# A change to a kernel

A Trainium2 kernel in Tile for eight cores. Each change is traced through the code before it is run; then its result is given, and at the end why.

## The reference

~~~python
import numpy as np
import jax
import jax.numpy as jnp
def _softmax(x, axis=-1):
    return jax.nn.softmax(x, axis=axis)
def _gelu(x):
    return jax.nn.gelu(x, approximate=True)
def _silu(x):
    return jax.nn.silu(x)
def _sigmoid(x):
    return jax.nn.sigmoid(x)
def _layernorm(x, axis=-1, eps=1e-05):
    m = jnp.mean(x, axis=axis, keepdims=True)
    v = jnp.var(x, axis=axis, keepdims=True)
    return (x - m) / jnp.sqrt(v + eps)
def _scatter_add(tgt, idx, src, axis=0):
    return tgt.at[idx].add(src)
def _segment_sum(src, seg, n):
    return jax.ops.segment_sum(src, seg, n)
kernel_name = 'mk_seq_postln_d1_jaxref_r8_cc7ee3'
def setup_float32(seed: int=0):
    np.random.seed(seed)
    _w = jnp.asarray
    def _L0_attn_setup():
        import jax, jax.numpy as jnp
        import numpy as np
        EMBED_DIM = 128
        NUM_HEADS = 16
        HEAD_DIM = EMBED_DIM // NUM_HEADS
        WL_CHANNELS = 16
        BATCH = 1
        SEQ = 128
        KERR = 2.7e-18 * 1000000.0
        SCALE = 1.0 / np.sqrt(HEAD_DIM)
        W_INIT = 0.02
        key = jax.random.key(0)
        ks = jax.random.split(key, 7)
        x = jax.random.normal(ks[0], (BATCH, SEQ, EMBED_DIM), dtype=jnp.float32)
        Wq = jax.random.normal(ks[1], (EMBED_DIM, EMBED_DIM), dtype=jnp.float32) * W_INIT
        Wk = jax.random.normal(ks[2], (EMBED_DIM, EMBED_DIM), dtype=jnp.float32) * W_INIT
        Wv = jax.random.normal(ks[3], (EMBED_DIM, EMBED_DIM), dtype=jnp.float32) * W_INIT
        Wo = jax.random.normal(ks[4], (EMBED_DIM, EMBED_DIM), dtype=jnp.float32) * W_INIT
        bq = jnp.zeros((EMBED_DIM,), jnp.float32)
        bk = jnp.zeros((EMBED_DIM,), jnp.float32)
        bv = jnp.zeros((EMBED_DIM,), jnp.float32)
        bo = jnp.zeros((EMBED_DIM,), jnp.float32)
        phase_modulators = jax.random.normal(ks[5], (WL_CHANNELS, NUM_HEADS), dtype=jnp.float32)
        interference_weights = jnp.ones((WL_CHANNELS,), jnp.float32)
        return {'x': x, 'Wq': Wq, 'bq': bq, 'Wk': Wk, 'bk': bk, 'Wv': Wv, 'bv': bv, 'Wo': Wo, 'bo': bo, 'phase_modulators': phase_modulators, 'interference_weights': interference_weights}
    _L0_attn_in = _L0_attn_setup()
    def _L0_ffn_setup():
        import jax, jax.numpy as jnp
        import numpy as np
        TOP_K = 2
        key = jax.random.key(0)
        ks = jax.random.split(key, 5)
        B, T, D, F, E = (2, 256, 128, 512, 8)
        x = jax.random.normal(ks[0], (B, T, D), dtype=jnp.float32)
        router_w = jax.random.normal(ks[1], (D, E + 1), dtype=jnp.float32) * 0.02
        router_b = jax.random.normal(ks[2], (E + 1,), dtype=jnp.float32) * 0.02
        w1 = jax.random.normal(ks[3], (E, D, F), dtype=jnp.float32) * 0.02
        w2 = jax.random.normal(ks[4], (E, F, D), dtype=jnp.float32) * 0.02
        return {'x': x, 'router_w': router_w, 'router_b': router_b, 'w1': w1, 'w2': w2}
    _L0_ffn_in = _L0_ffn_setup()
    _d = {'L0_attn_x': _L0_attn_in['x'], 'L0_attn_Wq': _L0_attn_in['Wq'], 'L0_attn_bq': _L0_attn_in['bq'], 'L0_attn_Wk': _L0_attn_in['Wk'], 'L0_attn_bk': _L0_attn_in['bk'], 'L0_attn_Wv': _L0_attn_in['Wv'], 'L0_attn_bv': _L0_attn_in['bv'], 'L0_attn_Wo': _L0_attn_in['Wo'], 'L0_attn_bo': _L0_attn_in['bo'], 'L0_attn_phase_modulators': _L0_attn_in['phase_modulators'], 'L0_attn_interference_weights': _L0_attn_in['interference_weights'], 'L0_ffn_router_w': _L0_ffn_in['router_w'], 'L0_ffn_router_b': _L0_ffn_in['router_b'], 'L0_ffn_w1': _L0_ffn_in['w1'], 'L0_ffn_w2': _L0_ffn_in['w2']}
    _x0 = _d['L0_attn_x']
    _d['L0_attn_x'] = jax.random.normal(jax.random.fold_in(jax.random.key(0), 1), (4, 1024, 128), dtype=_x0.dtype)
    del _x0
    return _d
def reference_float32(L0_attn_x, L0_attn_Wq, L0_attn_bq, L0_attn_Wk, L0_attn_bk, L0_attn_Wv, L0_attn_bv, L0_attn_Wo, L0_attn_bo, L0_attn_phase_modulators, L0_attn_interference_weights, L0_ffn_router_w, L0_ffn_router_b, L0_ffn_w1, L0_ffn_w2):
    def _L0_attn_ref(x, Wq, bq, Wk, bk, Wv, bv, Wo, bo, phase_modulators, interference_weights):
        import jax, jax.numpy as jnp
        import numpy as np
        EMBED_DIM = 128
        NUM_HEADS = 16
        HEAD_DIM = EMBED_DIM // NUM_HEADS
        WL_CHANNELS = 16
        BATCH = 1
        SEQ = 128
        KERR = 2.7e-18 * 1000000.0
        SCALE = 1.0 / np.sqrt(HEAD_DIM)
        W_INIT = 0.02
        B, S, E = x.shape
        H, D = (NUM_HEADS, HEAD_DIM)
        def proj(W, b):
            y = jnp.einsum('bse,ef->bsf', x, W) + b
            return y.reshape(B, S, H, D).transpose(0, 2, 1, 3)
        Q = proj(Wq, bq)
        K = proj(Wk, bk)
        V = proj(Wv, bv)
        cos_pm = jnp.cos(phase_modulators)
        def wl_step(acc, wl):
            cpm, iw = wl
            m = cpm[None, :, None, None]
            Qw = Q * m
            Kw = K * m
            scores = jnp.einsum('bhqd,bhkd->bhqk', Qw, Kw) * SCALE
            scores = scores * jnp.cos(KERR * scores * scores)
            attn = jax.nn.softmax(scores, axis=-1)
            out = jnp.einsum('bhqk,bhkd->bhqd', attn, V)
            return (acc + out * iw, None)
        acc0 = jnp.zeros((B, H, S, D), x.dtype)
        acc, _ = jax.lax.scan(wl_step, acc0, (cos_pm, interference_weights))
        combined = acc / WL_CHANNELS
        combined = combined.transpose(0, 2, 1, 3).reshape(B, S, E)
        return jnp.einsum('bse,ef->bsf', combined, Wo) + bo
    def _L0_ffn_ref(x, router_w, router_b, w1, w2):
        import jax, jax.numpy as jnp
        import numpy as np
        TOP_K = 2
        E = w1.shape[0]
        logits = x @ router_w + router_b
        probs = jax.nn.softmax(logits, axis=-1)
        top_v, top_i = jax.lax.top_k(probs, TOP_K)
        gates = jnp.sum(jax.nn.one_hot(top_i, E + 1, dtype=x.dtype) * top_v[..., None], axis=-2)
        h = jax.nn.gelu(jnp.einsum('btd,edf->ebtf', x, w1), approximate=False)
        y = jnp.einsum('ebtf,efd->ebtd', h, w2)
        out = jnp.einsum('bte,ebtd->btd', gates[..., :E], y) + gates[..., E:] * x
        return out
    x = L0_attn_x
    x = _layernorm(x + _L0_attn_ref(x, L0_attn_Wq, L0_attn_bq, L0_attn_Wk, L0_attn_bk, L0_attn_Wv, L0_attn_bv, L0_attn_Wo, L0_attn_bo, L0_attn_phase_modulators, L0_attn_interference_weights), axis=-1)
    x = _layernorm(x + _L0_ffn_ref(x, L0_ffn_router_w, L0_ffn_router_b, L0_ffn_w1, L0_ffn_w2), axis=-1)
    return x
_drawn_inputs = setup_float32
def setup_float32(seed=0):
    import zlib
    import numpy as np
    out = dict(_drawn_inputs(seed))
    spreads = {'L0_attn_bq': (0.0, 0.8),
     'L0_attn_bk': (0.0, 0.8),
     'L0_attn_bv': (0.0, 0.375),
     'L0_attn_bo': (0.0, 0.1),
     'L0_attn_interference_weights': (1.0, 0.6)}
    factors = {'L0_attn_Wq': 8.0,
     'L0_attn_Wk': 8.0,
     'L0_attn_Wv': 8.0,
     'L0_attn_Wo': 2.925,
     'L0_attn_phase_modulators': 8.0,
     'L0_ffn_router_w': 6.429,
     'L0_ffn_router_b': 8.0,
     'L0_ffn_w1': 5.623,
     'L0_ffn_w2': 5.541}
    for name, (base, spread) in spreads.items():
        noise = np.random.default_rng([zlib.crc32(name.encode()), seed]).standard_normal(out[name].shape)
        drawn = base * np.exp(spread * noise) if base else spread * noise
        out[name] = jnp.asarray(drawn.astype(out[name].dtype))
    for name, factor in factors.items():
        out[name] = (out[name] * factor).astype(out[name].dtype)
    return out
def setup_inputs():
    return {k: jnp.asarray(v).astype(jnp.bfloat16) for k, v in setup_float32(0).items()}
def reference(**inputs):
    out = reference_float32(**{k: v.astype(jnp.float32) for k, v in inputs.items()})
    return jax.tree.map(lambda v: v.astype(jnp.bfloat16), out)
~~~

## The kernel

This version passes the check below. Parts that the changes do not touch are left out, as marked.

~~~python
import math
import ml_dtypes
import numpy as np
from concourse import bass, mybir
N_CORES = 8
H, W, D = 16, 16, 8
E_DIM = 128
SEQ, QN = 1024, 512
KT = SEQ // 128
QC = QN // 128
J = 3
NE, F = 8, 512
EPS = 1e-5
LOG2E = 1.0 / math.log(2.0)
T_SCALE = LOG2E / math.sqrt(D) * 256.0
MAGIC = 12582912.0
TWO_PI = 2.0 * math.pi
TWO_PI_HI = 6.28125
PI_HI = 3.140625
KERR = 2.7e-18 * 1000000.0
LIMIT = (100.0 * 256.0 / T_SCALE) ** 2
VS = 32 * H
BF = mybir.dt.bfloat16
F32 = mybir.dt.float32
F32R = mybir.dt.float32r
I16 = mybir.dt.int16
I32 = mybir.dt.int32
ALU = mybir.AluOpType
ACT = mybir.ActivationFunctionType
AX = mybir.AxisListType
NT = 2 * H
AHEAD, SKEW, POOL_END, ACT_END, LATE = 1, 6, 4, 1, 0.2
HALVED = ()
PA_BUFS, UD_BUFS, UP_BUFS, NZ_BUFS, NM_BUFS = 4, 6, 3, 12, 3
GROUPS = ((0, 8), (8, 16), (16, 24), (24, 28), (28, 30), (30, 31), (31, 32))
def grp(T):
    return next(g for g in GROUPS if g[0] <= T < g[1])
def n_chunks(g):
    return 2 if g[1] - g[0] == 8 else 4
def n_kt(k):
    return KT if k[3] < 0 else KT // 2
def plan():
    STEP, DT, LAT = 0.265, 0.02, 0.25
    chans = [(T, (T + k) % 4, i, u) for T in range(NT) for i in range(2) for k in range(4) for u in ((0, 1) if T in HALVED else (-1,))]
    lin = []
    chan_left, mm_left = [16 if T in HALVED else 8 for T in range(NT)], [0] * NT
    ops = []
    free = dict(PE=0.0, ACT=0.2, DVE=1.4, POOL=0.0)
    done = {}
    queue = {g: [] for g in range(4)}
    cur = {g: None for g in range(4)}
    bufs = dict(ACT=PA_BUFS, DVE=UD_BUFS, POOL=UP_BUFS)
    owner, sc_free, rel = {}, [0.0, 0.0], []
    score_n, evac_n, full_prev = 0, 0, False
    norm_q, rb_out, wo_q, wo_cnt = [], [], [], 0
    nz_free, nm_free = NZ_BUFS, NM_BUFS
    pre = dict(PE=[], ACT=[], DVE=[], POOL=[])
    for j in range(J):
        pre["DVE"].append((("vscale", j), 2.3, 4.5 * j, None, False))
    for k, n in enumerate((9, 10, 11, 0, 1, 2, 3, 4, 5, 6, 7, 8)):
        pre["PE"].append((("proj", n), 0.25, 11.6 + 2.6 * k, None, True))
        pre["ACT"].append((("hi", n), 0.5, 0.0, ("proj", n), False))
        if n < 9:
            pre["DVE"].append((("lo", n), 0.66, 0.0, ("hi", n), False))
        else:
            pre["PE"].append((("nrm", n), 0.15, 0.0, ("hi", n), False))
        if k > 6:
            c = k - 7
            pre["PE" if c % 2 else "DVE"].append((("chk", c), 0.5, 0.0, ("chk", c - 1) if c else ("nrm", 11), False))
    nz_done, zc_done, norm_n = 0, 0, 0
    t = 0.0
    def have(key, lat=LAT):
        return key in done and done[key] + lat <= t
    def load(g, dur):
        soon = sum(n_kt(k) * (1.0 if done["tile", k] <= t + dur + 0.3 else LATE) for k in queue[g])
        return soon + (n_kt(cur[g][0]) - cur[g][1] if cur[g] else 0)
    def oldest():
        return min(k[0] for k in chans + lin)
    def pick(on_act, dur):
        if not chans and (on_act or not lin):
            return None
        T0 = oldest()
        cand = [c + (0,) for c in chans[:32] if c[0] <= T0 + AHEAD]
        if not on_act:
            cand = lin + cand
        cand = [k for k in cand if have(("evac", k[0] // 2, 1 if k[3] == 0 else 3), 0.1)]
        if not cand:
            return None
        k = min(cand, key=lambda k: (load(k[1], dur) + SKEW * (k[0] - T0), k))
        T = k[0]
        if k[:4] in chans:
            chans.remove(k[:4])
            chan_left[T] -= 1
            mm_left[T] += n_kt(k) if on_act else J * n_kt(k)
            if not on_act:
                lin.extend(k[:4] + (j,) for j in range(1, J))
        else:
            lin.remove(k)
        return k
    def release_t16(k):
        h = k[0] // 2
        if not any(c[0] // 2 == h for c in chans + lin):
            done["t16", h] = max(free.values())
    def run(eng, dur, op, key=None):
        ops.append((t, len(ops), op))
        free[eng] = t + dur
        if key:
            done[key] = t + dur
    while wo_cnt < NT:
        for r in [r for r in rel if r[0] <= t]:
            rel.remove(r)
            bufs[r[1]] += 1
        for eng in pre:
            if free[eng] <= t and pre[eng]:
                key, dur, t0, dep, sc = pre[eng][0]
                if t >= t0 and (dep is None or have(dep)):
                    ok = [x for x in sc_free if x <= t] if sc else [0]
                    if ok:
                        if sc:
                            sc_free.remove(ok[0])
                        pre[eng].pop(0)
                        run(eng, dur, key, key)
                        if key[0] == "lo" or (key[0] == "hi" and key[1] >= 9):
                            sc_free.append(t + dur + LAT)
                        if eng == "PE":
                            full_prev = True
        if free["ACT"] <= t:
            h, c = divmod(evac_n, 4)
            if nz_done < NT and have(("pv", nz_done)) and nz_free:
                nz_free -= 1
                run("ACT", 0.48, ("nz", nz_done), ("nz", nz_done))
                nz_done += 1
            elif evac_n < 4 * H and have(("score", h, c)):
                run("ACT", 0.905, ("evac", h, c), ("evac", h, c))
                sc_free.append(t + 0.905 + LAT)
                evac_n += 1
            elif bufs["ACT"] and len(chans) > ACT_END:
                k = pick(True, 3.6)
                if k:
                    bufs["ACT"] -= 1
                    owner[k] = "ACT"
                    run("ACT", 3.6 if k[3] < 0 else 1.89, ("aexp", k), ("tile", k))
                    queue[k[1]].append(k)
                    release_t16(k)
        if free["DVE"] <= t:
            a, b = next(g for g in GROUPS if g[0] <= min(zc_done, NT) - 1 < g[1]) if zc_done else (0, 99)
            if zc_done == b and ("recip", a) not in done and have(("zc", b - 1)):
                run("DVE", 2.2 if b - a == 8 else 1.1, ("recip", a), ("recip", a))
                norm_q += list(range(a, b))
            elif rb_out and have(("rb", rb_out[0])) and nm_free:
                T = rb_out.pop(0)
                nm_free -= 1
                nz_free += 1
                run("DVE", 0.67, ("norm", T), ("norm", T))
                sc_free.append(t + 0.67 + LAT)
                wo_q.append(T)
        for eng, dur in (("DVE", 1.2), ("POOL", 3.65)):
            if free[eng] <= t and bufs[eng] and (eng == "DVE" or len(chans) * J + len(lin) > POOL_END):
                k = pick(False, dur)
                if k:
                    bufs[eng] -= 1
                    owner[k] = eng
                    run(eng, dur if k[3] < 0 else 0.535 * dur, ("lexp", k, eng == "POOL"), ("tile", k))
                    queue[k[1]].append(k)
                    release_t16(k)
        if free["PE"] <= t:
            h, c = divmod(score_n, 4)
            sc_ok = [x for x in sc_free if x <= t]
            op = None
            if score_n < 4 * H and sc_ok and (h < 2 or have(("t16", h - 2))) and (h < 4 or have(("lo", 3 * (h // 4) - 1))):
                sc_free.remove(sc_ok[0])
                run("PE", 0.55, ("score", h, c), ("score", h, c))
                score_n += 1
                full_prev = True
            elif zc_done < nz_done and have(("nz", zc_done)) and (zc_done not in [g[0] for g in GROUPS] or zc_done == 0
                                                                 or have(("recip", [g[0] for g in GROUPS if g[1] == zc_done][0]))):
                run("PE", 0.3 if n_chunks(grp(zc_done)) == 2 else 0.6, ("zc", zc_done), ("zc", zc_done))
                zc_done += 1
                full_prev = True
            elif norm_q and sc_ok and have(("recip", grp(norm_q[0])[0])) and (
                    len(rb_out) == 0 and (t - done.get(("norm", norm_q[0] - 1), 0) > 5 or nz_free < 3 or score_n == 4 * H)):
                T = norm_q.pop(0)
                sc_free.remove(sc_ok[0])
                run("PE", 0.3 if n_chunks(grp(T)) == 2 else 0.6, ("rb", T), ("rb", T))
                rb_out.append(T)
                full_prev = True
            elif wo_q and have(("norm", wo_q[0])):
                T = wo_q.pop(0)
                nm_free += 1
                run("PE", 0.4, ("wo", T, wo_cnt == NT - 1))
                wo_cnt += 1
                full_prev = True
            else:
                mms = []
                for g in range(4):
                    if cur[g] is None:
                        ready = sorted((done["tile", k] + LAT, n) for n, k in enumerate(queue[g])
                                       if (k[0] < 2 or have(("nz", k[0] - 2))) and (owner[k] == "ACT" or have(("vscale", k[4]))))
                        ready = [(queue[g][n][0], r, n) for r, n in ready if r <= t]
                        if ready:
                            cur[g] = [queue[g].pop(min(ready)[2]), 0]
                    if cur[g]:
                        k, kt = cur[g]
                        T = k[0]
                        mm_left[T] -= 1
                        mms.append([k, kt + (4 if k[3] == 1 else 0), False, False])
                        if mm_left[T] == 0 and chan_left[T] == 0:
                            done["pv", T] = t + STEP
                        if kt == n_kt(k) - 1:
                            rel.append((t + STEP + LAT, owner[k]))
                            cur[g] = None
                        else:
                            cur[g][1] = kt + 1
                if mms:
                    run("PE", STEP + (0.109 if full_prev else 0.0), ("pv", mms))
                    full_prev = False
        t += DT
        assert t < 2000.0
    ops.sort(key=lambda o: o[:2])
    ends = {}
    for mm in (mm for _, _, op in ops if op[0] == "pv" for mm in op[1]):
        key = mm[0][:2]
        mm[2] = key not in ends
        ends[key] = mm
    for mm in ends.values():
        mm[3] = True
    return [op for _, _, op in ops]
def _tables():
    scales = [float(np.float32(2.0 ** (-j / J)).astype(ml_dtypes.bfloat16)) for j in range(J)]
    shifts = [-math.log2(a) for a in scales]
    p = np.arange(128)
    ident = np.eye(128, dtype=np.float32)
    sel = np.zeros((128, 248), np.float32)
    for s in range(8):
        sel[16 * s + 8, 120 + s] = 1.0
    seliw = np.zeros((128, 2, 128), np.float32)
    for par in range(2):
        for s in range(8):
            w = 4 * (2 * par + s % 2) + s // 2
            seliw[w, par, 16 * s:16 * s + 16] = 1.0 / W
    blk = (p[:, None] // 8 == np.arange(16)[None, :]).astype(np.float32)
    tab = np.concatenate([sel, blk, seliw.reshape(128, -1)], 1)
    r = (p % 32) // 8
    masks = np.stack([-(r == 1).astype(np.float32), -(r == 2).astype(np.float32)], 1)
    return scales, shifts, tab.astype(ml_dtypes.bfloat16), masks, ident
def input_shard_spec():
    return {"L0_attn_x": (("core_a", "core_b"), None, None)}
def kernel(tc, ins, outs):
    nc = tc.nc
    scales, shifts, tab_np, masks_np, ident_np = _tables()
    x = ins["L0_attn_x"]
    out = outs[0]
    ident_d = nc.inline_tensor(ident_np.astype(ml_dtypes.bfloat16))
    tab_d = nc.inline_tensor(tab_np)
    mask_d = nc.inline_tensor(masks_np.astype(np.float32))
    identf_d = nc.inline_tensor(ident_np)
    def row(name):
        return ins[name][:].rearrange("(o n) -> o n", o=1)
    half = nc.sync.partition_id() % 2
    with tc.sbuf_pool(name="const", bufs=1) as cp, \
            tc.psum_pool(name="ps", bufs=1) as pp, \
            tc.sbuf_pool(name="scores", bufs=1) as tp16:
        wp_cm = tc.sbuf_pool(name="work", bufs=1)
        wp = wp_cm.__enter__()
        nz_cm = tc.sbuf_pool(name="norm", bufs=1)
        nzp = nz_cm.__enter__()
        def slot(name):
            return nzp.tile([128, 1024], BF, name=name, tag="nz", bufs=NZ_BUFS)
        xk = slot("xk")[:].rearrange("p (c e) -> p c e", c=KT)
        bpad = slot("bpad")[0:1, :].rearrange("p (n h r d) -> p n h r d", n=2, h=H, r=4)
        raw = slot("raw")
        braw = raw[0:1, 0:384].rearrange("p (n e) -> p n e", n=3)
        iw16 = raw[0:16, 384:385]
        pmb = raw[:, 512:768]
        ident = raw[:, 768:896]
        coef = slot("coef")
        kk, c2 = coef[:, 0:512].bitcast(F32), coef[:, 512:1024].bitcast(F32)
        xkT = slot("xkT")
        wpad = slot("wpad")[:].rearrange("p (n h r d) -> p n h r d", n=2, h=H, r=4)
        hi_ts = slot("hi_t")
        sq_ts = slot("sq")
        misc = slot("misc")
        tab = misc[:, 0:520]
# ... lines 284 to 286 left out
        mask = cp.tile([128, 2], F32, name="mask")
        identf = cp.tile([128, 128], F32, name="identf")
        bo = cp.tile([1, 128], BF, name="bo")
        xq = cp.tile([128, QC, E_DIM], BF, name="xq")
        rw = cp.tile([128, NE + 1], BF, name="rw")
        rb = cp.tile([1, NE + 1], BF, name="rb")
        nc.sync.dma_start(out=xk.rearrange("p (u c) e -> p u (c e)", u=2), in_=x[0].rearrange("(u p c) e -> p u (c e)", u=2, p=128))
        nc.scalar.dma_start(out=pmb, in_=ins["L0_attn_phase_modulators"][:, :].rearrange("w h -> (w h)").partition_broadcast(128))
        nc.sync.dma_start(out=ident, in_=ident_d[:, :])
        nc.scalar.dma_start(out=wraw[:, 0, :], in_=ins["L0_attn_Wq"][:, :])
        nc.sync.dma_start(out=wraw[:, 1, :], in_=ins["L0_attn_Wk"][:, :])
# ... lines 298 to 301 left out
        nc.sync.dma_start(out=braw[:, 2, :], in_=row("L0_attn_bv"))
        nc.sync.dma_start(out=tab, in_=tab_d[:, :])
        nc.sync.dma_start(out=identf[:], in_=identf_d[:, :])
        nc.sync.dma_start(out=iw16, in_=ins["L0_attn_interference_weights"][:].rearrange("(n o) -> n o", o=1))
        nc.sync.dma_start(out=bo[:], in_=row("L0_attn_bo"))
        nc.sync.dma_start(out=xq[:], in_=x[0, bass.ds(half * QN, QN), :].rearrange("(p c) e -> p c e", p=128))
        nc.sync.dma_start(out=rw[:], in_=ins["L0_ffn_router_w"][:, :])
        nc.sync.dma_start(out=rb[:], in_=row("L0_ffn_router_b"))
        woe = cp.tile([128, H, 128], BF, name="woe")
        wo_v = ins["L0_attn_Wo"][:, :].rearrange("(h d) e -> d h e", d=D)
        ENGINES = {mybir.EngineType.PE, mybir.EngineType.Activation, mybir.EngineType.DVE, mybir.EngineType.Pool}
        sel = cp.tile([128, 248], F32R, name="sel")
        selb = cp.tile([128, 16, 128], F32R, name="selb")
        fill = cp.tile([1, 2, 128], BF, name="fill")
        ones = cp.tile([1, 128], BF, name="ones")
        vst = cp.tile([128, J * KT * VS + 16], BF, name="vst")
        cexp = cp.tile([128, W * H], F32, name="cexp")
        cdve = cp.tile([128, W * H], F32, name="cdve")
        hi_n = [0]
        bcol = cp.tile([128, 10], F32, name="bcol")
        mbc = cp.tile([128, 8], F32, name="mbc")
        QT = [cp.tile([128, QN], BF, name=f"QT{i}") for i in range(4)]
        KTt = [cp.tile([128, SEQ], BF, name=f"KT{i}") for i in range(4)]
        projs, his, sqs = {}, {}, {}
        half_pe = nc.tensor.partition_id() % 2
        xq_cols = xkT[:, bass.ds(half_pe * QN, QN)]
        def vblk(j, k0, k1, lo, hi):
            return vst[:, 16 + (j * KT + k0) * VS:16 + (j * KT + k1) * VS].rearrange("p (a m) -> p a m", m=32)[:, :, lo:hi]
        def wblk(n, i):
            return wpad[:, n, 4 * i:4 * i + 4].rearrange("p g r d -> p (g r d)")
        def pad_heads(eng, dst, src, n, h0, h1):
            eng.tensor_copy(dst[:, n, h0:h1], src[:, n, D * h0:D * h1].rearrange("p (h d) -> p h d", d=D).unsqueeze(2).to_broadcast([src.shape[0], h1 - h0, 4, D]))
        def emit_proj(n):
            if n < 9:
                i, m, cc = n // 3 + 1, min(n % 3, 1), max(n % 3 - 1, 0)
                w_ = wblk(m, i)
            else:
                i, m, cc = 0, min(n - 9, 1), max(n - 10, 0)
                w_ = wraw[:, m, :]
            projs[n] = pp.tile([128, 512], F32, name="pj", tag="sc", bufs=2)
            nc.tensor.matmul(projs[n][:], lhsT=w_, rhs=xq_cols if m == 0 else xkT[:, 512 * cc:512 * cc + 512], start=True, stop=True)
        def split_hi(ps, m, i):
            hi_t = (hi_ts if hi_n[0] != 2 else sq_ts)[:, 512 * (hi_n[0] % 2):512 * (hi_n[0] % 2) + 512]
            hi_n[0] += 1
            nc.scalar.activation(hi_t, ps, ACT.Identity, bias=mbc[:, 4 * m + i:4 * m + i + 1], scale=mask[:, m:m + 1])
            return hi_t
        def split_lo(dst, ps, hi_t, m, i):
            nc.vector.scalar_tensor_tensor(dst, ps, bcol[:, 4 * m + i:4 * m + i + 1], hi_t, op0=ALU.add, op1=ALU.add)
        def emit_hi(n):
            if n < 9:
                i, m = n // 3 + 1, min(n % 3, 1)
                his[n] = split_hi(projs[n][:], m, i)
            else:
                m = min(n - 9, 1)
                sqs[n] = sq_ts[:, 512 * (n % 2):512 * (n % 2) + 512]
                nc.scalar.activation(sqs[n], projs[n][:], ACT.Square, bias=bcol[:, 8 + m:9 + m])
        def emit_lo(n):
            i, m, cc = n // 3 + 1, min(n % 3, 1), max(n % 3 - 1, 0)
            dst = QT[i][:] if m == 0 else KTt[i][:, 512 * cc:512 * cc + 512]
            split_lo(dst, projs[n][:], his[n], m, i)
        warm = cp.tile([128, 1024], BF, name="warm")
        def keep_busy(n, tag, bufs, ps=None):
            if ps is None:
                ps = pp.tile([128, 512], F32, name="warmp", tag=tag, bufs=bufs)
            for _ in range(n):
                nc.tensor.matmul(ps[:], lhsT=warm[:, 0:128], rhs=warm[:, bass.ds(half_pe * QN, QN)], start=True, stop=True)
            return ps
        order = tc.manual_schedule(engines=ENGINES)
        order.__enter__()
# ... lines 371 to 376 left out
        for j in range(J):
            nc.gpsimd.memset(vblk(j, 0, KT, 8, 9), scales[j])
        for n in range(2):
            pad_heads(nc.gpsimd, wpad, wraw, n, 4, 16)
        nc.gpsimd.tensor_copy(selb[:].rearrange("p v (s m) -> p (v s) m", m=16), ident.unsqueeze(2).to_broadcast([128, 128, 16]))
        nc.gpsimd.tensor_copy(sel[:], tab[:, 0:248])
        nc.gpsimd.memset(fill[:], 1.0)
        for n in range(2):
            nc.gpsimd.memset(fill[:, n, :].rearrange("p (c r) -> p c r", c=4)[:, :, 0:8 * n + 8], 0.0)
        nc.gpsimd.memset(woe[:], 0.0)
        nc.vector.memset(ones[:], 1.0)
        nc.vector.memset(scratch, 0.0)
        nc.scalar.activation(scratch, scratch, ACT.Sin)
        nc.vector.memset(vst[:, 0:12 * VS].rearrange("p (a m) -> p a m", m=32)[:, :, 0:16], 0.0)
        nc.vector.tensor_scalar(kk, pmb, 1.0 / math.pi, MAGIC, op0=ALU.mult, op1=ALU.add)
        nc.vector.tensor_scalar(kk, kk, MAGIC, None, op0=ALU.subtract)
        nc.vector.scalar_tensor_tensor(c2, kk, -PI_HI, pmb, op0=ALU.mult, op1=ALU.add)
        nc.vector.scalar_tensor_tensor(c2, kk, -(math.pi - PI_HI), c2, op0=ALU.mult, op1=ALU.add)
        nc.vector.tensor_scalar(c2, c2, 3.1415925, -3.1415925, op0=ALU.min, op1=ALU.max)
        for hv in range(2):
            tp = pp.tile([128, 512], BF, name="tp", tag="pv", bufs=2)
            for c in range(4):
                nc.tensor.transpose(tp[:, 128 * c:128 * c + 128], xk[:, 4 * hv + c, :], ident)
            if hv == 1:
                for n in range(2):
# ... lines 402 to 404 left out
        bps = pp.tile([128, 10], F32, name="bps", tag="wo", bufs=1)
# ... lines 406 to 411 left out
        for n in range(2):
            nc.vector.tensor_scalar(mbc[:, 4 * n:4 * n + 4], bcol[:, 4 * n:4 * n + 4], mask[:, n:n + 1], None, op0=ALU.mult)
        nc.scalar.activation(c2, c2, ACT.Sin)
        nc.scalar.activation(scratch, scratch, ACT.Exp)
        blocks, vps = [], []
        for m, cc, tag, bufs in ((0, 0, "zc", 1), (1, 0, "pv", 2), (1, 1, "sc", 2)):
            ps = pp.tile([128, 512], F32, name="pj0", tag=tag, bufs=bufs)
# ... lines 419 to 421 left out
        for hv in range(2):
            ps = pp.tile([128, 512], F32, name="pv0", tag="wo" if hv == 0 else "pv", bufs=1 + hv)
# ... lines 424 to 437 left out
        def emit_vscale(j):
            src = [vps[hv][:].rearrange("p (a d) -> p a d", d=D) for hv in range(2)]
            for hv in range(2):
                nc.vector.tensor_scalar(vblk(j, 4 * hv, 4 * hv + 4, 0, 8), src[hv], scales[j], None, op0=ALU.mult)
            for hv in range(2):
                nc.vector.scalar_tensor_tensor(vblk(j, 4 * hv, 4 * hv + 4, 9, 16), src[hv][:, :, 0:7], scales[j],
                                               vblk(j, 4 * hv, 4 * hv + 4, 0, 7), op0=ALU.mult, op1=ALU.subtract)
        iwc = cp.tile([128, 2], F32, name="iwc")
        flag = cp.tile([1, 1], I32, name="flag")
        chk = {}
        def emit_nrm(n):
            if n == 9:
                chk["np"] = pp.tile([128, KT + QC, H], F32, name="nps", tag="wo", bufs=1)
            for c in range(4):
                nc.tensor.matmul(chk["np"][:, 4 * (n - 9) + c, :], lhsT=sqs[n][:, 128 * c:128 * c + 128], rhs=tab[:, 248:264], start=True, stop=True)
        def emit_chk(k):
# ... lines 454 to 457 left out
            elif k == 1:
                chk["nmp"] = pp.tile([16, 2, 128], F32, name="nmp", tag="wo", bufs=1)
# ... lines 460 to 466 left out
            elif k == 3:
                npt = pp.tile([128, 18], F32, name="npt", tag="wo", bufs=1)
                chk["pt"], chk["iw"] = npt[0:1, 0:16], npt[:, 16:18]
                nc.tensor.transpose(chk["pt"], chk["pr"], identf[0:16, 0:16])
                for par in range(2):
                    nc.tensor.matmul(chk["iw"][:, par:par + 1], lhsT=tab[0:16, 264 + 128 * par:392 + 128 * par], rhs=iw16, start=True, stop=True)
            else:
                nmax = norms[0:1, 35:36]
                nc.vector.tensor_reduce(nmax, chk["pt"], axis=AX.X, op=ALU.max)
                nc.vector.tensor_scalar(flag[:], nmax, LIMIT, None, op0=ALU.is_le)
                nc.vector.tensor_scalar(flag[:], flag[:], -1.0, 1.0, op0=ALU.mult, op1=ALU.add)
                nc.vector.tensor_copy(iwc[:], chk["iw"])
        t16s, scs, tiles, pvs, nzs, zcs, rs, rbps, nms = {}, {}, {}, {}, {}, {}, {}, {}, {}
        pools = {}
        def col_of(T, g, i):
            w, h = 4 * (2 * (T % 2) + i) + g, T // 2
            return slice(w * H + h, w * H + h + 1)
        def part(u):
            return slice(0, KT * QN) if u < 0 else slice(KT * QN // 2 * u, KT * QN // 2 * (u + 1))
        def emit_score(h, c):
            i, g = h // 4, h % 4
            if (h, c) == (1, 0):
                keep_busy(7, "zc", 1)
            if c == 0:
                t16s[h] = tp16.tile([128, SEQ * QN // 128], I16, name="t16", bufs=2)
            ps = scs[h, c] = pp.tile([128, 1024], F32, name="sc", tag="sc", bufs=2)
            for b in range(2):
                kt = 2 * c + b
                nc.tensor.matmul(ps[:, 512 * b:512 * b + 512], lhsT=KTt[i][32 * g:32 * g + 24, 128 * kt:128 * kt + 128],
                                 rhs=QT[i][32 * g:32 * g + 24, :], start=True, stop=True)
        def emit_evac(h, c):
            nc.scalar.activation(t16s[h][:, 1024 * c:1024 * c + 1024], scs[h, c][:], ACT.Copy, scale=T_SCALE)
        def emit_act_exp(key):
            T, g, i, u, j = key
            tiles[key] = pt = wp.tile([128, SEQ * QN // 128], BF, name="pa", bufs=PA_BUFS)
            nc.scalar.activation(pt[:, part(u)], t16s[T // 2][:, part(u)], ACT.Exp, scale=cexp[:, col_of(T, g, i)])
        def emit_lin_exp(key, on_pool):
            T, g, i, u, j = key
            if on_pool:
                ut = wp.tile([128, SEQ * QN // 128], I16, name="up", bufs=UP_BUFS)
            else:
                ut = wp.tile([128, SEQ * QN // 128], I16, name="ud", bufs=UD_BUFS)
            tiles[key] = ut.bitcast(BF)
            (nc.gpsimd if on_pool else nc.vector).tensor_scalar(
                ut[:, part(u)], t16s[T // 2][:, part(u)], cdve[:, col_of(T, g, i)], 16256.0 + 128.0 * shifts[j], op0=ALU.mult, op1=ALU.add)
        def emit_pv(mms):
            if not pvs:
                keep_busy(4, "zc", 1)
            for (T, g, i, u, j), kt, first, last in mms:
                if T not in pvs:
                    pvs[T] = pp.tile([128, QN], F32, name="pv", tag="pv", bufs=2)
                base = (j * KT + kt) * VS + 32 * (T // 2) + (16 if i == 0 else 0)
                nc.tensor.matmul(pvs[T][32 * g:32 * g + 32, :], lhsT=vst[:, base:base + 32],
                                 rhs=tiles[T, g, i, u, j][:, 512 * kt:512 * kt + 512], start=first, stop=last)
        def emit_nz(T):
            nzs[T] = nzp.tile([128, QN], F32R, name="nz", bufs=NZ_BUFS)
            nc.scalar.copy(nzs[T][:], pvs[T][:])
        def emit_zc(T):
            a, b = grp(T)
            n, nch = b - a, n_chunks((a, b))
            cw, rows = QN // nch, 128 // nch
            if T == a:
                zcs[a] = pp.tile([128, cw], F32, name="zc", tag="zc", bufs=1)
                if 8 * n < rows:
                    nc.tensor.matmul(zcs[a][:], lhsT=fill[:, n - 1, :], rhs=ones[:], start=True, stop=False)
            for c in range(nch):
                off = rows * c + 8 * (T - a)
                nc.tensor.matmul(zcs[a][:], lhsT=sel[:, 120 - off:248 - off], rhs=nzs[T][:, cw * c:cw * c + cw],
                                 start=(T == a and c == 0 and 8 * n == rows), stop=(T == b - 1 and c == nch - 1))
        def emit_recip(a):
            if a == GROUPS[-1][0]:
                keep_busy(4, "pv", 2)
            cw = QN // n_chunks(grp(a))
            rs[a] = nzp.tile([128, cw], F32R, name="r", bufs=2)
            with nc.allow_low_precision(reason="float32r holds what the matmul reads"):
                nc.vector.reciprocal(rs[a][:], zcs[a][:])
        def emit_rb(T):
            a, b = grp(T)
            nch = n_chunks((a, b))
            cw, rows = QN // nch, 128 // nch
            rbps[T] = pp.tile([128, QN], F32, name="rbp", tag="sc", bufs=2)
            for c in range(nch):
                nc.tensor.matmul(rbps[T][:, cw * c:cw * c + cw], lhsT=selb[:, rows * c // 8 + T - a, :], rhs=rs[a][:], start=True, stop=True)
        def emit_norm(T):
            if T == NT - 1:
                keep_busy(3, "pv", 2)
            nms[T] = nzp.tile([128, QN], BF, name="nm", bufs=NM_BUFS)
            nc.vector.scalar_tensor_tensor(nms[T][:], nzs[T][:].bitcast(F32), iwc[:, T % 2:T % 2 + 1], rbps[T][:], op0=ALU.mult, op1=ALU.mult)
        def emit_wo(T, last):
            if "wo" not in pools:
                pools["wo"] = pp.tile([128, QC, E_DIM], F32, name="wo", tag="wo", bufs=1)
                for c in range(QC):
                    nc.tensor.matmul(pools["wo"][:, c, :], lhsT=ones[:], rhs=bo[:], start=(c == 0), stop=False)
            wo = pools["wo"]
            for c in range(QC):
                nc.tensor.matmul(wo[:, c, :], lhsT=nms[T][:, 128 * c:128 * c + 128], rhs=woe[:, T // 2, :],
                                 start=False, stop=last and c == QC - 1)
# ... lines 564 to 566 left out
        res = cp.tile([128, QC, E_DIM], F32, name="res")
# ... lines 568 to 570 left out
        w1 = tp16.tile([128, NE, F], BF, name="w1", tag="t16", bufs=2)
        w2 = tp16.tile([128, NE, 4, E_DIM], BF, name="w2", tag="t16", bufs=2)
# ... lines 573 to 579 left out
        with tc.If(unsafe, preferred_fallthrough_block=False):
            with tc.sbuf_pool(name="redo", bufs=1) as fp:
                att = fp.tile([128, H, QC, D], F32, name="att")
                iwr = fp.tile([128, W], BF, name="iwr")
                iwf = fp.tile([128, W], F32, name="iwf")
                wof = fp.tile([128, E_DIM], BF, name="wof")
                bof = fp.tile([128, E_DIM], BF, name="bof")
# ... lines 587 to 596 left out
                with tc.For_i(0, H * QC, 1) as n:
                    qh = fp.tile([24, 128], BF, name="qh")
                    kh = fp.tile([24, SEQ], BF, name="kh")
                    nc.sync.dma_start(out=qh[:], in_=qd[bass.ds(n * 32, 24), :])
                    nc.sync.dma_start(out=kh[:], in_=kd[bass.ds((n // QC) * 32, 24), :])
                    acc = fp.tile([128, SEQ], F32, name="facc")
                    s0 = fp.tile([128, SEQ], F32, name="fs0")
                    sps = pp.tile([128, 1024], F32, name="fsc", tag="sc", bufs=2)
# ... lines 605 to 608 left out
                    with tc.For_i(0, W, 1) as w:
                        s_ = fp.tile([128, SEQ], F32, name="fs")
                        z_ = fp.tile([128, SEQ], F32, name="fz")
                        n_ = fp.tile([128, SEQ], F32, name="fn")
                        cw = fp.tile([128, 1], F32, name="fcw")
                        nmx_ = fp.tile([128, 1], F32, name="fm")
                        sm_ = fp.tile([128, 1], F32, name="fsum")
# ... lines 616 to 633 left out
                    op_ = pp.tile([128, D], F32, name="fo", tag="zc", bufs=1)
                    pt_ = fp.tile([128, SEQ], BF, name="fp")
                    for hv in range(2):
                        tps = pp.tile([128, 512], F32, name="ft", tag="pv", bufs=2)
# ... lines 638 to 644 left out
                tps = pp.tile([128, 512], F32, name="ft2", tag="pv", bufs=2)
                fat = fp.tile([128, 512], BF, name="fat")
                attc = fp.tile([128, QC, E_DIM], F32, name="attc")
# ... lines 648 to 651 left out
                rps = pp.tile([128, QC, E_DIM], F32, name="fr", tag="zc", bufs=1)
# ... lines 653 to 656 left out
        with tc.sbuf_pool(name="tail", bufs=1, reuse_waits="tile") as wp:
            st = wp.tile([128, 2, QC, 6], F32, name="st")
            mv = wp.tile([128, 2, QC, 2], F32, name="mv")
            std = wp.tile([128, 2, QC], F32, name="std")
            rstd = wp.tile([128, 2, QC], F32, name="rstd")
            mhalf = wp.tile([128, QC], F32, name="mhalf")
            epst = wp.tile([128, 1], F32, name="epst")
            dummy = wp.tile([1, 1], F32, name="dummy")
            x1 = wp.tile([128, QC, E_DIM], F32, name="x1")
            x1T = wp.tile([128, QN], BF, name="x1T")
            x1L = wp.tile([128, QN], BF, name="x1L")
            pr = wp.tile([128, QC, NE + 1], F32, name="pr")
            den = wp.tile([128, QC, NE + 1], F32, name="den")
            sm = wp.tile([128, QC], F32, name="sm")
            top = wp.tile([128, QC, 8], F32, name="top")
            lgs = wp.tile([128, QC, NE + 1], F32, name="lgs")
            rest = wp.tile([128, QC, NE + 1], F32, name="rest")
            gate = wp.tile([128, QC, NE + 1], F32, name="gate")
            gx = wp.tile([128, QC], F32, name="gx")
            acc = wp.tile([128, QC, E_DIM], F32, name="acc")
            mine = wp.tile([128, 2, 2 * E_DIM], BF, name="mine")
            every = wp.tile([128, 2, N_CORES, 2 * E_DIM], BF, name="every")
            hps, hts, yps = {}, {}, {}
            def layernorm(n, dst, src, c0, c1, on_pool=False):
                for c in range(c0, c1):
                    nc.vector.bn_stats(st[:, n, c, :], src[:, c, :])
# ... lines 683 to 692 left out
            def touch(func):
                nc.scalar.activation(dummy[:], dummy[:], func)
            def transposes(v):
                tps = pp.tile([128, 256], F32, name="tpf", tag="pv", bufs=2)
                for c in range(2):
                    nc.tensor.transpose(tps[:, 128 * c:128 * c + 128], x1[:, 2 * v + c, :], identf[:])
                nc.scalar.copy(x1T[:, 256 * v:256 * v + 256], tps[:])
                nc.vector.tensor_tensor(x1L[:, 256 * v:256 * v + 256], tps[:], x1T[:, 256 * v:256 * v + 256], op=ALU.subtract)
            def ffn_up(v, e):
                hps[v, e] = pp.tile([128, 1024], F32, name="hp", tag="sc", bufs=2)
                for f in range(4):
                    nc.tensor.matmul(hps[v, e][:, 256 * f:256 * f + 256], lhsT=w1[:, e, 128 * f:128 * f + 128], rhs=x1T[:, 256 * v:256 * v + 256], start=True, stop=True)
            def ffn_gelu(v, e):
                hts[v, e] = wp.tile([128, 4, 256], BF, name="hT", bufs=4)
                nc.scalar.activation(hts[v, e][:].rearrange("p f n -> p (f n)"), hps[v, e][:], ACT.Gelu)
            def ffn_down(v, e):
                yps[v, e] = pp.tile([128, 2, E_DIM], F32, name="yp", tag=("pv", "pv", "wo")[e % 3], bufs=(2, 2, 1)[e % 3])
                for c in range(2):
                    for f in range(4):
                        nc.tensor.matmul(yps[v, e][:, c, :], lhsT=hts[v, e][:, f, 128 * c:128 * c + 128], rhs=w2[:, e, f, :], start=(f == 0), stop=(f == 3))
            def ffn_acc(v, e):
                for c in range(2 * v, 2 * v + 2):
                    nc.vector.scalar_tensor_tensor(acc[:, c, :], yps[v, e][:, c - 2 * v, :], gate[:, c, e:e + 1], acc[:, c, :], op0=ALU.mult, op1=ALU.add)
            def wide(t):
                return t.unsqueeze(2).to_broadcast([128, QC, NE + 1])
            with tc.manual_schedule(engines={mybir.EngineType.PE, mybir.EngineType.Activation, mybir.EngineType.DVE}):
# ... lines 719 to 722 left out
                lg = pp.tile([128, QC, NE + 1], F32, name="lg", tag="zc", bufs=1)
# ... lines 724 to 777 left out
~~~

## The check

Each version is built for the chip and then run in the instruction-level simulator with its race detector on. The run must end, and the outputs must be finite and agree with the reference within bounds. A version can fail by a data race, a semaphore race, a deadlock, NaN or inf, wrong values, a read of memory that it has not written, or a refusal by the build. The simulator fills memory that was never written with NaN and refuses most reads of bytes that still belong to an earlier tile. Tile gives a tile its slot at its first write; tiles of one tag take their slots in the order in which the code first writes them, while other ready work may be reordered; a deadlock over slots is found when the kernel is built.

## Change 1, to the kernel above

~~~diff
--- before.py
+++ after.py
@@ -30,7 +30,7 @@
 AX = mybir.AxisListType
 NT = 2 * H
 AHEAD, SKEW, POOL_END, ACT_END, LATE = 1, 6, 4, 1, 0.2
-HALVED = ()
+HALVED = (31,)
 PA_BUFS, UD_BUFS, UP_BUFS, NZ_BUFS, NM_BUFS = 4, 6, 3, 12, 3
 GROUPS = ((0, 8), (8, 16), (16, 24), (24, 28), (28, 30), (30, 31), (31, 32))
 def grp(T):
@@ -49,7 +49,7 @@
     done = {}
     queue = {g: [] for g in range(4)}
     cur = {g: None for g in range(4)}
-    bufs = dict(ACT=PA_BUFS, DVE=UD_BUFS, POOL=UP_BUFS)
+    bufs = dict(ACT=list(range(PA_BUFS)), DVE=list(range(UD_BUFS)), POOL=list(range(UP_BUFS)))
     owner, sc_free, rel = {}, [0.0, 0.0], []
     score_n, evac_n, full_prev = 0, 0, False
     norm_q, rb_out, wo_q, wo_cnt = [], [], [], 0
@@ -109,7 +109,7 @@
     while wo_cnt < NT:
         for r in [r for r in rel if r[0] <= t]:
             rel.remove(r)
-            bufs[r[1]] += 1
+            bufs[r[1][0]].append(r[1][1])
         for eng in pre:
             if free[eng] <= t and pre[eng]:
                 key, dur, t0, dep, sc = pre[eng][0]
@@ -137,9 +137,8 @@
             elif bufs["ACT"] and len(chans) > ACT_END:
                 k = pick(True, 3.6)
                 if k:
-                    bufs["ACT"] -= 1
-                    owner[k] = "ACT"
-                    run("ACT", 3.6 if k[3] < 0 else 1.89, ("aexp", k), ("tile", k))
+                    owner[k] = ("ACT", bufs["ACT"].pop(0))
+                    run("ACT", 3.6 if k[3] < 0 else 1.89, ("aexp", k, owner[k][1]), ("tile", k))
                     queue[k[1]].append(k)
                     release_t16(k)
         if free["DVE"] <= t:
@@ -158,9 +157,8 @@
             if free[eng] <= t and bufs[eng] and (eng == "DVE" or len(chans) * J + len(lin) > POOL_END):
                 k = pick(False, dur)
                 if k:
-                    bufs[eng] -= 1
-                    owner[k] = eng
-                    run(eng, dur if k[3] < 0 else 0.535 * dur, ("lexp", k, eng == "POOL"), ("tile", k))
+                    owner[k] = (eng, bufs[eng].pop(0))
+                    run(eng, dur if k[3] < 0 else 0.535 * dur, ("lexp", k, owner[k][1], eng == "POOL"), ("tile", k))
                     queue[k[1]].append(k)
                     release_t16(k)
         if free["PE"] <= t:
@@ -195,7 +193,7 @@
                 for g in range(4):
                     if cur[g] is None:
                         ready = sorted((done["tile", k] + LAT, n) for n, k in enumerate(queue[g])
-                                       if (k[0] < 2 or have(("nz", k[0] - 2))) and (owner[k] == "ACT" or have(("vscale", k[4]))))
+                                       if (k[0] < 2 or have(("nz", k[0] - 2))) and (owner[k][0] == "ACT" or have(("vscale", k[4]))))
                         ready = [(queue[g][n][0], r, n) for r, n in ready if r <= t]
                         if ready:
                             cur[g] = [queue[g].pop(min(ready)[2]), 0]
@@ -228,6 +226,9 @@
 def _tables():
     scales = [float(np.float32(2.0 ** (-j / J)).astype(ml_dtypes.bfloat16)) for j in range(J)]
     shifts = [-math.log2(a) for a in scales]
+    f = np.arange(0, 1, 1 / 4096)[:, None] + np.array(shifts)[None, :]
+    lin = ((1 + f - np.floor(f)) * 2.0 ** np.floor(f) * np.array(scales)[None, :]).sum(1) / 2.0 ** np.arange(0, 1, 1 / 4096)
+    gain = math.sqrt(lin.min() * lin.max())
     p = np.arange(128)
     ident = np.eye(128, dtype=np.float32)
     sel = np.zeros((128, 248), np.float32)
@@ -242,12 +243,12 @@
     tab = np.concatenate([sel, blk, seliw.reshape(128, -1)], 1)
     r = (p % 32) // 8
     masks = np.stack([-(r == 1).astype(np.float32), -(r == 2).astype(np.float32)], 1)
-    return scales, shifts, tab.astype(ml_dtypes.bfloat16), masks, ident
+    return scales, shifts, gain, tab.astype(ml_dtypes.bfloat16), masks, ident
 def input_shard_spec():
     return {"L0_attn_x": (("core_a", "core_b"), None, None)}
 def kernel(tc, ins, outs):
     nc = tc.nc
-    scales, shifts, tab_np, masks_np, ident_np = _tables()
+    scales, shifts, gain, tab_np, masks_np, ident_np = _tables()
     x = ins["L0_attn_x"]
     out = outs[0]
     ident_d = nc.inline_tensor(ident_np.astype(ml_dtypes.bfloat16))
@@ -318,6 +319,7 @@
         cexp = cp.tile([128, W * H], F32, name="cexp")
         cdve = cp.tile([128, W * H], F32, name="cdve")
         hi_n = [0]
+        lgain = cp.tile([128, 1], F32, name="lgain")
         bcol = cp.tile([128, 10], F32, name="bcol")
         mbc = cp.tile([128, 8], F32, name="mbc")
         QT = [cp.tile([128, QN], BF, name=f"QT{i}") for i in range(4)]
@@ -385,6 +387,7 @@
             nc.gpsimd.memset(fill[:, n, :].rearrange("p (c r) -> p c r", c=4)[:, :, 0:8 * n + 8], 0.0)
         nc.gpsimd.memset(woe[:], 0.0)
         nc.vector.memset(ones[:], 1.0)
+        nc.vector.memset(lgain[:], math.log(gain))
         nc.vector.memset(scratch, 0.0)
         nc.scalar.activation(scratch, scratch, ACT.Sin)
         nc.vector.memset(vst[:, 0:12 * VS].rearrange("p (a m) -> p a m", m=32)[:, :, 0:16], 0.0)
@@ -496,16 +499,16 @@
                                  rhs=QT[i][32 * g:32 * g + 24, :], start=True, stop=True)
         def emit_evac(h, c):
             nc.scalar.activation(t16s[h][:, 1024 * c:1024 * c + 1024], scs[h, c][:], ACT.Copy, scale=T_SCALE)
-        def emit_act_exp(key):
+        expo = {(n, k): wp.tile([128, SEQ * QN // 128], dt, name=f"{n}{k}")
+                for n, dt, cnt in (("pa", BF, PA_BUFS), ("ud", I16, UD_BUFS), ("up", I16, UP_BUFS)) for k in range(cnt)}
+        def emit_act_exp(key, slot):
             T, g, i, u, j = key
-            tiles[key] = pt = wp.tile([128, SEQ * QN // 128], BF, name="pa", bufs=PA_BUFS)
-            nc.scalar.activation(pt[:, part(u)], t16s[T // 2][:, part(u)], ACT.Exp, scale=cexp[:, col_of(T, g, i)])
-        def emit_lin_exp(key, on_pool):
+            tiles[key] = pt = expo["pa", slot]
+            nc.scalar.activation(pt[:, part(u)], t16s[T // 2][:, part(u)], ACT.Exp, scale=cexp[:, col_of(T, g, i)],
+                                 **(dict(bias=lgain[:]) if u >= 0 else {}))
+        def emit_lin_exp(key, slot, on_pool):
             T, g, i, u, j = key
-            if on_pool:
-                ut = wp.tile([128, SEQ * QN // 128], I16, name="up", bufs=UP_BUFS)
-            else:
-                ut = wp.tile([128, SEQ * QN // 128], I16, name="ud", bufs=UD_BUFS)
+            ut = expo["up" if on_pool else "ud", slot]
             tiles[key] = ut.bitcast(BF)
             (nc.gpsimd if on_pool else nc.vector).tensor_scalar(
                 ut[:, part(u)], t16s[T // 2][:, part(u)], cdve[:, col_of(T, g, i)], 16256.0 + 128.0 * shifts[j], op0=ALU.mult, op1=ALU.add)
~~~

### Trace

**Step 1. Hunks in order.**
- `HALVED = (31,)`: T=31's channels become 16 half channels (u=0, 1).
- `bufs=dict(ACT=list(range(PA_BUFS)), ...)`: free counts become free lists of slot numbers.
- `bufs[r[1][0]].append(r[1][1])`: a released slot number goes back to its own list.
- ACT, DVE and POOL picks: `owner[k]` becomes (engine, slot), and the op tuples gain the slot.
- `owner[k][0] == "ACT"`: the PE readiness test follows.
- `_tables`: computes `gain` and returns five values.
- `lgain`: a [128,1] F32 tile in the const pool, set by a DVE memset.
- `expo`: 13 fixed [128,4096] 2-byte tiles in pool `work`, replacing the rotating `pa`, `ud` and `up`. The exp emitters take a slot, and ACT adds a bias when u ≥ 0.

**Step 2. Does the planner count half channels correctly?** For T=31, `chans` gets (31, g, i, 0) and (31, g, i, 1) for 4 values of g and 2 of i, which is 16. `chan_left[31]` starts at 16. `n_kt(k)` is 4 because k[3] ≥ 0. An ACT pick adds 4 to `mm_left` and a linear first pick adds 3·4=12. The other two j values are appended with `k[:4] + (j,)`, which keeps u. `mm_left[T] -= 1` runs once per matmul, and `done["pv", 31]` also needs `chan_left[T] == 0`. The counts agree. The last trip of a half is kt=3, and `kt == n_kt(k) - 1` releases the slot. Nothing is lost.

**Step 3. Can the plan stall until `t < 2000.0` fails?** DVE has no end threshold, so it takes whatever channels ACT and POOL leave. When T0=30 at most 8+16 channels remain, inside `chans[:32]`, and T=31 is within T0+AHEAD. A slot comes back through `rel` whenever PE finishes its tile. PE takes tiles for T=31 after `nz` of 29, which does not depend on T=31. No circular need appears.

**Step 4. Which columns does a half write and read?** `part(0)` is 0..2047 and `part(1)` is 2048..4095. For u=1 the plan stores `kt + 4`, so the matmul reads from 512·4=2048 up to 512·7+511=4095. For u=0 it reads 0..2047. The same kt enters `base = (j * KT + kt) * VS + ...`, so keys 4..7 meet their own values in `vst`. The largest base is (2·8+7)·512 + 480 + 16 = 12272, and 12272+32=12304 is the width of `vst`. In bounds. The unwritten half of a tile is never read under that key.

**Step 5. Is t16 written before a half is read?** The candidate filter asks for evac chunk 1 for u=0 and chunk 3 for u=1. Chunks 0 and 1 fill columns 0..2047. Evacs on ACT are planned in chunk order, so the writes are emitted before the read, and Tile orders the engines. A later evac of chunks 2 and 3 touches other columns. Closed by `1 if k[3] == 0 else 3`.

**Step 6. Fixed tiles: could a write overtake a matmul still reading the slot?** Take slot ("ud", 0), first filled by an early `lexp`. The plan appends the slot again at t+STEP+LAT after its last pv op, and only then can `pop(0)` return it. `ops.sort` goes by time, so in emission the last reading matmul precedes the new `tensor_scalar`. Both name the same tile, and Tile derives the write-after-read wait from the access history. At the end, a half written into a slot that held a full tile follows the same order. The I16 tile and its `bitcast(BF)` view are one tile. No unordered pair is seen.

**Step 7. Can those waits form a cycle?** Every wait points to an earlier instruction in one emission order, and the manual order of each engine follows that list. A tile that is only rewritten needs no new slot, so rotation of the exp tiles can no longer block anything. Before a slot is recycled its matmuls have been planned, so there is no cycle.

**Step 8. Do the 13 names get separate slots?** `name=f"{n}{k}"` gives pa0..pa3, ud0..ud5 and up0..up2, all distinct, in a pool with `bufs=1`. The list `QT{i}` in the const pool is made the same way, and all four stay live. The `wp` in the comprehension is the `work` pool, since `wp` is rebound only later, at the tail, and the emitters read `expo`.

**Step 9. Space, which is near the limit.** The 13 tiles take 13·8192=106496 bytes, as 4+6+3 buffers did. Scores take 16384. Norm takes 24576+2048+3072=29696. The printed const tiles come to about 59168 with `lgain` at 32 bytes: `vst` 24608, `selb` 8192, the KT tiles 8192, the QT tiles 4096, `woe` 4096, `warm` 2048, `res` 2048, `xq` 1024, `cexp` and `cdve` 2048, and the rest about 2.8 KB. That is 211744 in all. The Trainium skill's SBUF page leaves about 208 KiB, 212992 bytes. Lines 284 to 286 may hold more, so the total is not final, but the growth is 32 bytes against a printed margin of about 1,200.

**Step 10. Correction to the sum.** `cexp` and `cdve` at 1024 each were listed, but the 59168 left them out. Adding 2048 gives 213792, 800 bytes over 212992. The passing version by the same sum is 213760, already over, so some assumption is too large. The likely one is `res`; without it the sum is 211744 again. The margin of about 1,200 stands, and 32 bytes fit it unless unseen tiles fill it almost exactly.

**Step 11. Is mixing ACT and linear halves numerically sound?** A channel's two halves now share one accumulator and one denominator (row 8). A linear half sums three terms, each scales[j]·2^(x+shift_j)·(ripple), so about 3.1·2^x. An ACT half uses j=0 with scales[0]=1 and would be about a third as large. The bias gives exp(x·ln2 + log(gain)), with `gain` from `(1 + f - floor)·2^floor·scale` summed over j and divided by 2^f, the bf16 bit rule of 16256 + 128·(x+shift). `math.sqrt(lin.min() * lin.max())` centres the ripple. A half uses the bias whenever u ≥ 0; whole channels cancel any factor in their own ratio. The sums match, and only a small ripple remains, in one T of 32.

**Step 12. Is the biased ACTIVATE legal, and is `lgain` written first?** The ScalarE page of the Trainium skill allows bias and scale as [128,1] pointer operands with out = func(scale·in + bias). `lgain[:]` is F32 in SBUF on 128 partitions. `nc.vector.memset(lgain[:], math.log(gain))` is emitted in the setup, long before T=31, and Tile adds the wait. Its DVE neighbours are memsets of other tiles.

**Step 13. Accumulation flags.** `key = mm[0][:2]` is (T, g), so the first matmul of either half in quadrant g gets start and the last gets stop, whatever mixture of u, i and j lies between. The zero region is bank × quadrant g, so the four g groups do not clear each other.

**Step 14. Op tuples against emitters.** ("aexp", k, slot) fits `emit_act_exp(key, slot)`, and ("lexp", k, slot, on_pool) fits `emit_lin_exp(key, slot, on_pool)`. The dispatch is left out and unchanged. The old tuples also matched their emitters positionally.

**Step 15. Weighing.** The riskiest new access is an exp write into a reused `expo` slot while PE may still read it. It is closed by `bufs[r[1][0]].append(r[1][1])` together with the dependence on the named tile. The gain closes the numerical risk, and space stays a slight doubt. The forecast is a pass.

Verdict before the run: it passes the check (chance of passing: 86 in 100).

### Result

The version passed the check.

## Why change 1 passed

A near version gave wrong values:

~~~text
AssertionError: relative error 3.911670e-02 > 2e-2
assert 0.03911669875421194 < 0.02
~~~

From that version to this one:

~~~diff
--- before.py
+++ after.py
@@ -227,4 +227,7 @@
     scales = [float(np.float32(2.0 ** (-j / J)).astype(ml_dtypes.bfloat16)) for j in range(J)]
     shifts = [-math.log2(a) for a in scales]
+    f = np.arange(0, 1, 1 / 4096)[:, None] + np.array(shifts)[None, :]
+    lin = ((1 + f - np.floor(f)) * 2.0 ** np.floor(f) * np.array(scales)[None, :]).sum(1) / 2.0 ** np.arange(0, 1, 1 / 4096)
+    gain = math.sqrt(lin.min() * lin.max())
     p = np.arange(128)
     ident = np.eye(128, dtype=np.float32)
@@ -241,10 +244,10 @@
     r = (p % 32) // 8
     masks = np.stack([-(r == 1).astype(np.float32), -(r == 2).astype(np.float32)], 1)
-    return scales, shifts, tab.astype(ml_dtypes.bfloat16), masks, ident
+    return scales, shifts, gain, tab.astype(ml_dtypes.bfloat16), masks, ident
 def input_shard_spec():
     return {"L0_attn_x": (("core_a", "core_b"), None, None)}
 def kernel(tc, ins, outs):
     nc = tc.nc
-    scales, shifts, tab_np, masks_np, ident_np = _tables()
+    scales, shifts, gain, tab_np, masks_np, ident_np = _tables()
     x = ins["L0_attn_x"]
     out = outs[0]
@@ -317,4 +320,5 @@
         cdve = cp.tile([128, W * H], F32, name="cdve")
         hi_n = [0]
+        lgain = cp.tile([128, 1], F32, name="lgain")
         bcol = cp.tile([128, 10], F32, name="bcol")
         mbc = cp.tile([128, 8], F32, name="mbc")
@@ -384,4 +388,5 @@
         nc.gpsimd.memset(woe[:], 0.0)
         nc.vector.memset(ones[:], 1.0)
+        nc.vector.memset(lgain[:], math.log(gain))
         nc.vector.memset(scratch, 0.0)
         nc.scalar.activation(scratch, scratch, ACT.Sin)
@@ -500,5 +505,6 @@
             T, g, i, u, j = key
             tiles[key] = pt = expo["pa", slot]
-            nc.scalar.activation(pt[:, part(u)], t16s[T // 2][:, part(u)], ACT.Exp, scale=cexp[:, col_of(T, g, i)])
+            nc.scalar.activation(pt[:, part(u)], t16s[T // 2][:, part(u)], ACT.Exp, scale=cexp[:, col_of(T, g, i)],
+                                 **(dict(bias=lgain[:]) if u >= 0 else {}))
         def emit_lin_exp(key, slot, on_pool):
             T, g, i, u, j = key
~~~

The easiest break is numerical. A channel whose T is in `HALVED` has two halves of keys (u=0 and u=1). `pick` assigns each half on its own, so ACT can take one and DVE or Pool the other. Both add into the same rows of `pvs[T]`, and one denominator, row 8, divides them.

A linear half sums three terms, `scales[j]` times the bit-built exponential shifted by `shifts[j]`. Each is near 2^x with a ripple, together about 3.11 to 3.13 times 2^x. An ACT half uses j=0 alone, where `scales[0]` is 1, so it is 1 times 2^x. Mixed as they are, the keys of one half weigh about a third of the others, and a shared division cannot remove that. `dict(bias=lgain[:]) if u >= 0` with `math.log(gain)` lifts the ACT half by about 3.12.

The near version has the same halving without that bias and ends with 3.911670e-02 against 2e-2. The message names no channel, but only the gain lines differ, and the bias acts only where `u >= 0`, which is T=31; two ACT halves of one channel would cancel it, so a mixed pair in T=31 is the source. The kernel before the change had `HALVED = ()`: each channel ran on one method, and its own row 8 cancelled any constant factor. The rule comes from the code; the formula func(scale·in + bias) is the Trainium skill's ScalarE page. No chip run was made.

The trace in hindsight. The forecast was right. Step 11 decided it: it found the shared denominator, the factor near 3.1 and the bias that matches the halves, which the near run confirms.

Step 1 is false in "returns five values": `_tables` now returns six, and five was the old count. Step 10 is false in "the 59168 left them out": the named items with `cexp` and `cdve` make 56352, and the rest 2816, so 59168 holds them. Its 213792, "800 bytes over" and "already over" fall with it: the totals are 211744 after and 211712 before, both under 212992, and without `res` the sum is 209696, not "211744 again".

Steps 7 and 14 leaned on the left-out dispatch, and steps 9 and 10 on unseen tiles; the pass settles both doubts for this build.

To carry over. When a change splits one softmax row between two ways of computing the exponential, check that both carry the same constant factor, since a shared denominator cancels a factor only when every key has it.
